# A change to a kernel

A Trainium2 kernel in raw Bass. Each change is traced through the code before it is run; then its result is given, and at the end why.

## The kernel

This version passes the check below. Parts that the changes do not touch are left out, as marked.

~~~python
import concourse.bass as bass
from concourse import mybir
from contextlib import ExitStack
B, D, H, HD = 4, 256, 16, 16
P = 128
G = D // P
TB = 128
CH = 32
NC = TB // CH
N = B * TB
KC = 4
HIST = KC - 1
E, EG, TOPG, TOPK, SCALING = 32, 4, 2, 8, 2.5
EI = 128
SHARED = 2
NS = 16
QB = 32
TILE = 256
EW = 2 * G * EI + D
F32, I32 = mybir.dt.float32, mybir.dt.int32
ALU, ACT, AX = mybir.AluOpType, mybir.ActivationFunctionType, mybir.AxisListType
STEP_MAGIC = 1.5 * 2.0 ** 20
TAKEN = -3.0e38
LOG_EXP = "natural_log_exp_and_others"
TILE_BANKS = {"T": (0,), "GU": (1, 2, 3), "YT": (4,)}
LAG = 2
class Ring:
    def __init__(self, full, empty):
        self.full, self.empty = full, empty
        self.used, self.place, self.turn = [0] * len(full), {}, {}
    def take(self, name, i, banks):
        turn = self.turn.get(banks, 0)
        bank = banks[turn % len(banks)]
        self.turn[banks] = turn + 1
        self.place[name, i] = bank, self.used[bank]
        self.used[bank] += 1
        return self.place[name, i]
    def filled(self, engine, name, i):
        bank, use = self.place[name, i]
        engine.wait_ge(self.full[bank], use + 1)
        return bank
    def emptied(self, engine, name, i):
        bank, use = self.place[name, i]
        engine.wait_ge(self.empty[bank], use + 1)
class Steps:
    def __init__(self, sem):
        self.sem, self.n = sem, 0
    def did(self, instruction):
        instruction.then_inc(self.sem, 1)
        self.n += 1
    def wait(self, engine, back=0):
        engine.wait_ge(self.sem, self.n - back)
def stages(j, NB):
    on = {s: j + ahead for s, ahead in (("A", 2), ("B", 1), ("C", 0), ("P", -1)) if 0 <= j + ahead < NB}
    if "P" in on and (on["P"] + 1) % (NB // 2) == 0:
        on["H"] = on["P"] // (NB // 2)
    return on
def network_kernel(nc, x, wproj, wo, wdelta, wb_state, wgate, wc_state, wshared, wexp, wquant, sel,
                   ident, heads, mean, drow, brow, gbrow, convw, onorm, alog, bdelta, lower, out):
    T = x.shape[1]
# ... lines 61 to 67 stand in the diff
    NQ = -(-NTH // P)
    ROWS = E * CAP + E * TILE
# ... lines 70 to 75 stand in the diff
            return ctx.enter_context(nc.sbuf_tensor(name, shape, dt))
        def sb1(name, shape, dt=F32):
            return first.enter_context(nc.sbuf_tensor(name, shape, dt))
        def sem(name):
            return ctx.enter_context(nc.semaphore(name))
        identity = sb("identity", [P, P])
        w_quant = sb("w_quant", [P, G, D])
        one_col = sb("one_col", [P, 1])
        zero_col = sb("zero_col", [P, 1])
        eps_col = sb("eps_col", [P, 1])
        eps5_col = sb("eps5_col", [P, 1])
        least_col = sb("least_col", [P, 1])
        less_col = sb("less_col", [P, 1])
# ... lines 89 to 95 stand in the diff
        ones_all = sb("ones_all", [P, P])
        macc = sb("macc", [P, NC + 1, E])
        ecap1 = sb("ecap1", [P, E])
        tile_no = sb("tile_no", [P, NQ])
        tab = sb("tab", [P, HALVES, P], I32)
        ztab = sb("ztab", [P, HALVES, E], I32)
        cnt = sb("cnt", [P, E])
        cnt_i = sb("cnt_i", [P, E], I32)
        ntile = sb("ntile", [P, E])
        t_incl = sb("t_incl", [P, E])
        cmp_t = sb("cmp_t", [P, NQ, E])
        mul_t = sb("mul_t", [P, NQ, E])
        tab_f = sb("tab_f", [P, 2, 4])
        zeros = sb("zeros", [P, 2 * D])
        w_delta = sb("w_delta", [P, G, D])
        w_bs = sb("w_bs", [P, G, 2 * NS])
        w_cs = sb("w_cs", [P, D])
        d_diag = sb("d_diag", [P, G, P])
        bias_row = sb("bias_row", [1, 2 * D])
        ones_mean = sb("ones_mean", [P, 2 * NS])
        b_delta = sb("b_delta", [P, G])
        qs = sb("qs", [P, NC * D // QB, 3])
        w_proj = sb1("w_proj", [P, G, 4, D])
        w_o = sb1("w_o", [P, G, D])
        w_gate = sb1("w_gate", [P, G, E])
        w_shared = sb1("w_shared", [P, SHARED, EW])
        ones_head = sb1("ones_head", [P, P])
        gbias_row = sb1("gbias_row", [P, E])
        conv_w = sb1("conv_w", [P, 3, G, KC])
        o_norm = sb1("o_norm", [P, 1])
        lower_tri = sb1("lower_tri", [P, EG, EG])
        eye = sb1("eye", [P, CH])
        caps = sb1("caps", [P, E])
        m_strict = sb1("m_strict", [P, CH])
        m_incl = sb1("m_incl", [P, CH])
        s_mask = sb1("s_mask", [P, 2 * HD])
        par = sb1("par", [P, 2])
        upto = sb1("upto", [P, P])
        before = sb1("before", [P, P])
        x_in = sb1("x_in", [P, NC, D])
        x_res = sb1("x_res", [P, NC, D])
        sq = sb1("sq", [P, 2 * G, N])
        xn = sq[:, 0:G, :].rearrange("p g (c d) -> p (g c) d", d=D)
        xT = sq[:, G:2 * G, :]
        raw = sb1("raw", [P, 3 * G, B, HIST + TB])
        conv = sb1("conv", [P, 3 * G, N])
        beta = sb1("beta", [P, G, N])
        nq = sb1("nq", [P, 2, 2, G, N])
        kne = sb1("kne", [P, 2, G, N])
        kt = sb1("kt", [P, 2, G, B, NC, 2 * HD])
        bv = sb1("bv", [P, 2, G, B, NC, 2 * HD])
        a_c = sb1("a_c", [P, CH, 2 * H])
        tu = sb1("tu", [P, 2, CH, CH])
        tmp = sb1("tmp", [P, 2 * 240])
        tt = sb1("tt", [P, 2, CH, 2 * H])
        pt = sb1("pt", [P, 2, NC, H, CH])
        r_sb = sb1("r_sb", [P, D])
        u_sb = sb1("u_sb", [P, D])
        s_sb = sb1("s_sb", [P, G, B, 2 * HD])
        o = sb1("o", [P, 2, G, NC, B, 2 * HD])
        sq_o = sb1("sq_o", [P, NC * D])
        oT = sb1("oT", [P, G, N])
        o_rs = sb1("o_rs", [P, NC * H])
        xn_r = sb1("xn_r", [P, NR, NC, D])
        xT1 = sb1("xT1", [P, G, N])
        h_s = sb1("h_s", [P, SHARED, N])
        stats, mv, std, off = ({ph: sb1(f"{name}_{ph}", [P, NC] + tail) for ph in ("pre", "route")}
                               for name, tail in (("stats", [6]), ("mv", [2]), ("std", []), ("off", [])))
        scores = sb1("scores", [P, NC, E])
        choice = sb1("choice", [P, NC, E])
        top_g = sb1("top_g", [P, NC, EG, 8])
        gsum = sb1("gsum", [P, NC, EG])
        cmp1 = sb1("cmp1", [P, NC, EG, EG])
        cmp2 = sb1("cmp2", [P, NC, EG, EG])
        gmask = sb1("gmask", [P, NC, EG])
        top8 = sb1("top8", [P, NC, 8])
        left = sb1("left", [P, NC, E])
        wsum = sb1("wsum", [P, NC])
        gw = sb1("gw", [P, NC, E])
        took = sb1("took", [P, NC, E])
        posv = sb1("posv", [P, NC, E])
        qa0, qb0, qc0 = kne[:, 0, 0, :], kne[:, 0, 1, :], kne[:, 1, 0, :]
        silu_s = sq_o[:, 0:N]
        oh1 = sq_o[:].rearrange("p (c k e) -> p c k e", c=NC, k=TOPK)
        first.close()
        NX, NW, NY, NX3, NH = 6, 6, 4, 4, 3
        SL = -(-(NTH + LAG - 30) // (HB - 2))
        xt = sb("xt", [P, NX, 2, D])
        wr = sb("wr", [P, NW, EW])
        xT2 = sb("xT2", [P, NH, G, TILE])
        sg2 = sb("sg2", [P, NH, TILE])
        h2 = sb("h2", [P, NH, TILE])
# ... lines 188 to 193 stand in the diff
        xa = sb("xa", [P, NC, D])
        xq = sb("xq", [P, NC, D])
        xT3 = sb("xT3", [P, G, N])
        sq3 = sb("sq3", [P, 2 * G, N])
        d_all = sb("d_all", [P, TB])
        d_a = sb("d_a", [P, TB])
        d_bx = sb("d_bx", [P, TB])
        hs = sb("hs", [P, TB])
        h_last = sb("h_last", [P, 1])
        qb = sb("qb", [P, NC * D])
        qc = sb("qc", [P, NC * D])
        quantT = sb("quantT", [P, G, N])
        for ph in ("tail", "quant"):
            for room, name, tail in ((stats, "stats", [6]), (mv, "mv", [2]), (std, "std", []), (off, "off", [])):
                room[ph] = sb(f"{name}_{ph}", [P, NC] + tail)
        ps = ctx.enter_context(nc.psum_tensor("ps", [P, 8, 512], F32))
        ST, AP, RU, QP = 3, 4, 6, 7
        s_const = sem("s_const")
        s_x = sem("s_x")
        s_xres = sem("s_xres")
        s_x1st = sem("s_x1st")
        s_xf = [sem(f"s_xf{n}") for n in range(8)]
        s_xe = [sem(f"s_xe{n}") for n in range(8)]
        ring = Ring(s_xf, s_xe)
        PHASES = ("pre", "route", "tail", "quant")
        s_var, s_ln, s_std, s_off, s_xn = ({ph: sem(f"{name}_{ph}") for ph in PHASES}
                                           for name in ("s_var", "s_ln", "s_std", "s_off", "s_xn"))
        s_init = sem("s_init")
        s_aneg = sem("s_aneg")
        s_ready = sem("s_ready")
        s_wqp = sem("s_wqp")
        s_wq = sem("s_wq")
        s_hist = sem("s_hist")
        s_conv = sem("s_conv")
        s_silu = sem("s_silu")
        s_sq = sem("s_sq")
        s_n2s = sem("s_n2s")
        s_nln = sem("s_nln")
        s_norm = sem("s_norm")
        s_kn = sem("s_kn")
        s_prod = sem("s_prod")
        s_kne = sem("s_kne")
        s_ap = sem("s_ap")
        s_apf = sem("s_apf")
        s_tt = sem("s_tt")
        s_r = sem("s_r")
        s_qs = sem("s_qs")
        s_kt = sem("s_kt")
        s_bv = sem("s_bv")
        s_oT = sem("s_oT")
        s_rev = sem("s_rev")
        s_tr = sem("s_tr")
        s_uev = sem("s_uev")
        s_ku = sem("s_ku")
        s_pu = sem("s_pu")
        s_sev = sem("s_sev")
        s_oev = sem("s_oev")
        s_osq = sem("s_osq")
        s_ored = sem("s_ored")
        s_oln = sem("s_oln")
        s_orn = sem("s_orn")
        s_on = sem("s_on")
        s_took = sem("s_took")
# ... lines 257 to 263 stand in the diff
        s_ztab = sem("s_ztab")
        s_zero = sem("s_zero")
        s_ends = [sem(f"s_ends{h}") for h in range(HALVES)]
        s_xt = [sem(f"s_xt{n}") for n in range(NX)]
        s_wr = [sem(f"s_wr{n}") for n in range(NW)]
        s_2s = sem("s_2s")
        s_ys = [sem(f"s_ys{n}") for n in range(NY)]
        s_x3 = [sem(f"s_x3{n}") for n in range(NX3)]
        s_yg = [sem(f"s_yg{n}") for n in range(2)]
        s_comb = sem("s_comb")
        s_spi = sem("s_spi")
        s_sp = sem("s_sp")
        s_da = sem("s_da")
        s_hs = sem("s_hs")
        s_store = sem("s_store")
        s_d3, s_dq = sem("s_d3"), sem("s_dq")
        constants = ((qa0.rearrange("p (o d) -> p o d", d=D), wquant), (identity[:], ident), (a_log[:], alog),
                     (o_norm[:], onorm), (w_proj[:], wproj), (conv_w[:], convw), (ones_head[:], heads),
                     (w_o[:], wo), (w_gate[:], wgate), (gbias_row[:], gbrow), (lower_tri[:], lower),
                     (w_shared[:], wshared), (w_delta[:], wdelta), (w_bs[:], wb_state),
                     (d_diag[:].rearrange("p k d -> p (k d)"), drow), (bias_row[:, 0:D], brow[0:1, :]),
                     (bias_row[:, D:2 * D], brow[0:1, :]),
                     (ones_mean[:], mean), (b_delta[:], bdelta))
        constants += tuple((w_cs[32 * b:32 * b + 32, :], wc_state[32 * b:32 * b + 32, b * D:(b + 1) * D])
# ... lines 288 to 294 stand in the diff
        def by_quadrant(dram, sbuf):
            for b in range(B):
                yield dram[b].rearrange("(c t) d -> t c d", t=CH), sbuf[quad(b)]
        @block.tensor
        def _(pe):
            pe.wait_ge(s_const, ALL_CONST)
            pe.wait_ge(s_ready, 1)
            for g in range(G):
                for n in range(G):
                    last = pe.transpose(ps[:, g, n * P:(n + 1) * P],
                                        qa0[:, n * D + g * P:n * D + (g + 1) * P], identity[:])
                last.then_inc(s_wqp, 1)
            pe.wait_ge(s_wq, 2)
            pe.matmul(ps[:, ST, 0:D], identity[:], zeros[:, 0:D], start=True, stop=True)
            def into(name, i):
                bank, use = ring.take(name, i, TILE_BANKS.get(name, banks))
                if use:
                    pe.wait_ge(s_xe[bank], use)
                return bank
            def done(last, bank):
                last.then_inc(s_xf[bank], 1)
            banks = (0, 1, 2)
            def turn_rows(name, i, src, *gs):
                for g in gs or range(G):
                    bank = into(f"{name}{g}", i)
                    for c in range(NC):
                        last = pe.transpose(ps[:, bank, c * P:(c + 1) * P], src[:, c, g * P:(g + 1) * P],
                                            identity[:])
                    done(last, bank)
            def pairs(i, c):
                pe.wait_ge(s_kne, 2 * (i + 1))
                pe.wait_ge(s_prod, i + 1)
                pe.wait_ge(s_apf, NC * i + c)
                for b in range(B):
                    for e in range(2):
                        for g in range(G):
                            at = slice(b * TB + c * CH, b * TB + (c + 1) * CH)
                            for q in range(4):
                                last = pe.matmul(ps[quad(q), AP + g, b * 128 + e * 64:b * 128 + e * 64 + 64],
                                                 kne[quad(q), e, g, at], nq[quad(q), i % 2, :, g, at],
                                                 start=True, stop=True)
                last.then_inc(s_ap, 1)
            def from_state(j, c):
                n = NC * j + c
                pe.wait_ge(s_prod, j + 1)
                pe.wait_ge(s_sev, n + 1)
                if n:
                    pe.wait_ge(s_uev, n)
                    pe.wait_ge(s_oev, n)
                for kind, bank in ((0, RU), (1, QP)):
                    for g in range(G):
                        for b in range(B):
                            for q in range(4):
                                last = pe.matmul(ps[quad(q), bank, 32 * (4 * g + b):32 * (4 * g + b) + 32],
                                                 nq[quad(q), j % 2, kind, g, b * TB + c * CH:b * TB + (c + 1) * CH],
                                                 s_sb[quad(q), g, b, :], start=kind == 0 or (g == 0 and b == 0),
                                                 stop=kind == 0, skip_group_check=kind == 1)
                    if kind == 0:
# ... lines 353 to 386 left out
            def input_turn(i, g):
                pe.wait_ge(s_xn["pre"], i + 1)
# ... lines 389 to 413 left out
            def route_turn(p, g):
                pe.wait_ge(s_xn["route"], p + 1)
                turn_rows("RT", p, xn_r[:, p % NR], g)
# ... lines 417 to 457 left out
            for j in range(-2, NB + 1):
                on = stages(j, NB)
                a, b_, p = on.get("A"), on.get("B"), on.get("P")
                A, Bs, C, Ps = a is not None, b_ is not None, "C" in on, p is not None
# ... lines 462 to 469 left out
                if Ps:
# ... lines 471 to 481 left out
                if Ps:
# ... lines 483 to 494 left out
                if Ps:
# ... lines 496 to 500 left out
                if Ps:
# ... lines 502 to 504 left out
                if Ps:
# ... lines 506 to 511 left out
                if Ps:
# ... lines 513 to 515 left out
                if Ps:
# ... lines 517 to 536 left out
                if Ps:
# ... lines 538 to 541 left out
                if Ps:
# ... lines 543 to 588 left out
            pe.wait_ge(s_tab, HALVES)
# ... lines 590 to 592 left out
            def delta_turns(i):
                pe.wait_ge(s_xn["tail"], i + 1)
# ... lines 595 to 622 left out
            def quant_turns(i):
                pe.wait_ge(s_xn["quant"], i + 1)
# ... lines 625 to 665 left out
            for i in range(NB):
                if i == HB - 2:
# ... lines 668 to 683 left out
                    slots(2)
                    deltas(i + 1)
                    slots(1)
                    inputs(i + 1)
                    slots(2)
                    means(i + 1)
                slots(SL - 15)
            quant_turns(NB - 1)
            quant_rows(NB - 1, 0, 1)
        @block.sync
        def _(sp):
            for dst, src in constants:
                sp.dma_start(dst, src).then_inc(s_const, 16)
            def load_x(i):
                if i:
                    sp.wait_ge(s_xn["pre"], i)
                for src, dst in by_quadrant(x[:, i * TB:(i + 1) * TB, :], x_in):
                    sp.dma_start(dst, src).then_inc(s_x, 16)
            def load_res(i):
                if i:
                    sp.wait_ge(s_x1, i)
                    sp.dma_start(x1s[i - 1], x_res[:].rearrange("p c d -> p (c d)")).then_inc(s_x1st, 16)
                    sp.wait_ge(s_x1st, 16 * i)
                if i < NB:
                    for src, dst in by_quadrant(x[:, i * TB:(i + 1) * TB, :], x_res):
                        sp.dma_start(dst, src).then_inc(s_xres, 16)
            load_x(0)
            load_x(1)
            load_res(0)
            sp.wait_ge(s_init, 1)
            for h in range(HALVES):
                for n in range(E):
                    sp.dma_start(xs[h][E * CAP + n * TILE:E * CAP + (n + 1) * TILE, :]
                                 .rearrange("(p r) d -> p (r d)", r=2), zeros[:]).then_inc(s_zero, 16)
            def clear_end(h, e):
                sp.wait_ge(s_ztab, h + 1)
                at = sp.value_load(ztab[0:1, h, e:e + 1], min_val=0, max_val=ROWS - TILE)
                sp.dma_start(xs[h][bass.ds(at, TILE), :].rearrange("(p r) d -> p (r d)", r=2), zeros[:])\
                    .then_inc(s_ends[h], 16)
            load_x(2)
            load_x(3)
            for j in range(1, NB + 1):
                if j + 3 < NB:
                    load_x(j + 3)
                load_res(j)
                if j == HB + 1:
                    for e in range(E):
                        clear_end(0, e)
# ... lines 732 to 738 stand in the diff
                if t >= NX:
                    ring.filled(sp, "T", t - NX)
                sp.dma_start(xt[:, t % NX].rearrange("p r d -> p (r d)"),
                             xs[h][bass.ds(at, TILE), :].rearrange("(p r) d -> p (r d)", r=2))\
                    .then_inc(s_xt[t % NX], 16)
                q = 4 + n // P
                e = sp.value_load(tab[q:q + 1, h, n % P:n % P + 1], min_val=0, max_val=E - 1)
                if t >= NW:
                    ring.filled(sp, "YT", t - NW)
                sp.dma_start(wr[:, t % NW, :], wexp[bass.ds(e, 1), :, :].rearrange("o p w -> p (o w)"))\
                    .then_inc(s_wr[t % NW], 16)
# ... lines 750 to 772 stand in the diff
                h = i // HB
                if i % HB == 0:
                    for n in range(NY):
                        pool.wait_ge(s_ys[n], 16 * (-(-(NTH * (h + 1) - n) // NY)))
                for c in range(NC):
                    n = NC * i + c
                    if n >= NG:
                        pool.wait_ge(s_comb, n - NG + 1)
                    for k in range(TOPK):
                        if fetched >= 2:
                            pool.wait_ge(s_yg[fetched % 2], 16 * (fetched // 2))
                        nc.gpsimd.indirect_dma_start(
                            yg[:, n % NG, k, :], None,
                            ys[h][:, :], bass.IndirectOffsetOnAxis(idx_y[:, i, c, k:k + 1], 0))\
                            .then_inc(s_yg[fetched % 2], 16)
                        fetched += 1
        @block.scalar
        def _(act):
            CONV_ORDER = (2, 3, 0, 1, 4, 5)
            def root(ph, i):
                nc.scalar.preload_act_table_set(LOG_EXP)
                act.wait_ge(s_var[ph], NC * (i + 1))
                nc.scalar.activation(std[ph][:], mv[ph][:, :, 1], ACT.Ln, bias=eps5_col[:]).then_inc(s_ln[ph], 1)
                act.wait_ge(s_ln[ph], i + 1)
                nc.scalar.activation(std[ph][:], std[ph][:], ACT.Exp, scale=-0.5).then_inc(s_std[ph], 1)
            def rows(ph, i, dst, src):
                act.wait_ge(s_off[ph], i + 1)
                for c in range(NC):
                    last = nc.scalar.activation(dst[:, c, :], src[:, c, :], ACT.Identity, bias=off[ph][:, c:c + 1],
                                                scale=std[ph][:, c:c + 1])
                last.then_inc(s_xn[ph], 1)
            def input_rows(i):
# ... lines 805 to 813 stand in the diff
                rows("tail", i, xa, x3[:, i % NX3])
            def empty(name, i, dst, func=ACT.Copy, **more):
                bank = ring.filled(act, name, i)
                src = ps[:, bank, :]
                if len(dst.shape) == 3:
                    src = src.rearrange("p (c d) -> p c d", c=dst.shape[1])
                nc.scalar.activation(dst, src, func, **more).then_inc(s_xe[bank], 1)
            act.wait_ge(s_const, ALL_CONST)
            nc.scalar.activation(a_neg[:], a_log[:], ACT.Exp).then_inc(s_aneg, 1)
            for g in range(G):
                act.wait_ge(s_wqp, g + 1)
                nc.scalar.activation(w_quant[:, g, :], ps[:, g, 0:D], ACT.Copy).then_inc(s_wq, 1)
            def key_halves(i):
                act.wait_ge(s_kn, i + 1)
                if i:
                    act.wait_ge(s_ap, NC * i)
                for e in range(2):
                    nc.scalar.activation(kne[:, e], conv[:, G:2 * G, :], ACT.Copy, scale=par[:, e:e + 1])\
                        .then_inc(s_kne, 1)
            def new_rows(j, c):
                n = NC * j + c
                act.wait_ge(s_pu, n + 1)
                if j >= 2:
                    act.wait_ge(s_oT, j - 1)
                nc.scalar.activation(o[:, j % 2, :, c].rearrange("p g b m -> p g (b m)"),
                                     ps[:, QP, 0:D].rearrange("p (g n) -> p g n", g=G), ACT.Copy).then_inc(s_oev, 1)
            def new_values(j, c):
                n = NC * j + c
                act.wait_ge(s_tr, n + 1)
                if n:
                    act.wait_ge(s_pu, n)
                    act.wait_ge(s_ku, n)
                nc.scalar.activation(u_sb[:], ps[:, RU, D:2 * D], ACT.Copy).then_inc(s_uev, 1)
            def history(i):
                nc.scalar.activation(raw[:, :, :, 0:HIST], raw[:, :, :, TB:TB + HIST], ACT.Copy).then_inc(s_hist, 1)
                act.wait_ge(s_hist, i + 1)
            def raws(i, *ns):
                for n in ns:
                    bank = ring.filled(act, f"PROJ{n}", i)
                    if i:
                        act.wait_ge(s_bv, i)
                    by_chunk = ps[:, bank, :].rearrange("p (c b t) -> p b c t", c=NC, b=B)
                    nc.scalar.activation(conv[:, n, :].rearrange("p (b c t) -> p b c t", b=B, c=NC), by_chunk,
                                         ACT.Copy, scale=conv_w[:, n // G, n % G, HIST:])
                    nc.scalar.activation(raw[:, n, :, HIST:].rearrange("p b (c t) -> p b c t", c=NC), by_chunk,
                                         ACT.Copy).then_inc(s_xe[bank], 1)
            def betas(i, *gs):
                act.wait_ge(s_prod, i)
                for g in gs:
# ... lines 863 to 884 left out
                                         bias=least_col[:]).then_inc(s_nln, 1)
                for n in range(2):
                    act.wait_ge(s_nln, 2 * i + n + 1)
                    nc.scalar.activation(sq[:, G * n:G * n + G, :], sq[:, G * n:G * n + G, :], ACT.Exp,
                                         scale=-0.5).then_inc(s_norm, 1)
            def squares(p):
                act.wait_ge(s_oev, NC * (p + 1))
                if p:
                    act.wait_ge(s_idx, p)
                nc.scalar.activation(sq_o[:], o[:, p % 2].rearrange("p g c b m -> p (g c b m)"), ACT.Square).then_inc(s_osq, 1)
            def inverses(p):
                nc.scalar.preload_act_table_set(LOG_EXP)
                act.wait_ge(s_ored, p + 1)
                nc.scalar.activation(o_rs[:], o_rs[:], ACT.Ln, bias=eps_col[:], scale=1.0 / HD).then_inc(s_oln, 1)
                act.wait_ge(s_oln, p + 1)
                nc.scalar.activation(o_rs[:], o_rs[:], ACT.Exp, scale=-0.5).then_inc(s_orn, 1)
            def halves(name, i, dst, *gs):
                for g in gs or range(G):
                    empty(f"{name}{g}", i, dst[:, g, :])
            def sigmoids(p):
                bank = ring.filled(act, "LG", p)
                nc.scalar.activation(scores[:], ps[:, bank, 0:NC * E].rearrange("p (c e) -> p c e", c=NC),
                                     ACT.Sigmoid).then_inc(s_xe[bank], 1)
            def gate(p, n):
                if n:
                    ring.emptied(act, f"SU{n - 1}", p)
                empty(f"SG{n}", p, silu_s, ACT.Silu)
            act.wait_ge(s_ready, 1)
            for j in range(-2, NB + 1):
                on = stages(j, NB)
                a, b_, p = on.get("A"), on.get("B"), on.get("P")
                A, Bs, C, Ps = a is not None, b_ is not None, "C" in on, p is not None
                if Bs:
                    key_halves(b_)
                if Ps:
                    squares(p)
                    inverses(p)
                if A:
                    root("pre", a)
                if C:
                    new_values(j, 0)
                if A:
                    input_rows(a)
                if Ps:
                    root("route", p)
                if A:
                    halves("XT", a, xT, 1)
                    halves("XT", a, xT, 0)
                if Ps:
# ... lines 934 to 939 stand in the diff
                    history(a)
                    raws(a, 3)
                    raws(a, 2)
                    raws(a, 0)
                if Ps:
                    halves("RT", p, xT1, 0)
                if A:
                    raws(a, 5)
                    raws(a, 1)
                if C:
                    new_values(j, 1)
                if Ps:
                    gate(p, 0)
                if A:
                    betas(a, 1)
                if C:
                    new_rows(j, 1)
                if A:
                    silus(a, 0)
                    raws(a, 4)
                if Ps:
                    gate(p, 1)
                    sigmoids(p)
                if A:
                    silus(a, 1)
                if C:
                    new_values(j, 2)
                if A:
                    betas(a, 0)
                if C:
                    new_rows(j, 2)
                if A:
                    silus(a, 2)
                    silus(a, 3)
                    raised(a, 0)
                    raised(a, 1)
                    silus(a, 4)
                    raised(a, 3)
                if C:
                    new_values(j, 3)
                if A:
                    raised(a, 2)
                    norms(a)
                    silus(a, 5)
                if C:
                    new_rows(j, 3)
            def tile_in(t):
                if t >= NH:
# ... lines 988 to 1077 left out
            for i in range(NB):
                if i == HB - 2:
# ... lines 1080 to 1104 left out
        def _(dve):
# ... lines 1106 to 1125 left out
            def quantize(qa, qb, qc, n, st, between=None):
# ... lines 1127 to 1130 left out
                st.did(V.tensor_scalar(qb.bitcast(I32), qa.bitcast(I32), 0x7FFFFFFF, None, ALU.bitwise_and))
# ... lines 1132 to 1144 left out
                st.did(V.tensor_scalar(qc.bitcast(I32), qb.bitcast(I32), 0x7F800000, None, ALU.bitwise_and))
# ... lines 1146 to 1276 left out
            def solve(j0, j1):
                for j in range(j0, j1):
                    rows = CH - 1 - j
                    part = tmp[:, 0:2 * rows * j].rearrange("p (s i k) -> p s i k", s=2, k=j)
                    sT.wait(dve)
                    sT.did(V.tensor_tensor(part, tu[:, :, j + 1:, j:j + 1].broadcast_to([P, 2, rows, j]),
                                           tu[:, :, j:j + 1, 0:j].broadcast_to([P, 2, rows, j]), ALU.mult))
# ... lines 1284 to 1310 left out
            def head_norm(p):
                dve.wait_ge(s_orn, p + 1)
                flat = o[:, p % 2].rearrange("p g c b m -> p (g c b m)")
                rows = flat.rearrange("p (n d) -> p n d", d=HD)
                V.tensor_tensor(rows, rows, o_rs[:].unsqueeze(2).broadcast_to([P, NC * H, HD]), ALU.mult)\
# ... lines 1316 to 1320 left out
            def residual(p):
# ... lines 1322 to 1328 left out
                norm_stats(x_res, "route", sP)
            def route_rows(p):
                offsets("route", p)
# ... lines 1332 to 1349 left out
                st.did(V.tensor_tensor(cmp2[:], cmp2[:], lower_tri[:].unsqueeze(1).broadcast_to([P, NC, EG, EG]),
                                       ALU.mult))
                st.wait(dve)
                st.did(V.tensor_tensor(cmp1[:], cmp1[:], cmp2[:], ALU.add))
                st.wait(dve)
                st.did(V.tensor_reduce(gmask[:], cmp1[:], AX.X, ALU.add))
                st.wait(dve)
                st.did(V.tensor_scalar(gmask[:], gmask[:], float(TOPG), None, ALU.is_lt))
                st.wait(dve)
                grouped = choice[:].rearrange("p c (g s) -> p (c g) s", s=S)
                st.did(V.tensor_tensor(grouped, grouped, gmask[:].rearrange("p c g -> p (c g)").unsqueeze(2)
                                       .broadcast_to([P, NC * EG, S]), ALU.mult))
                st.wait(dve)
                st.did(V.tensor_scalar(choice[:], choice[:], 0.0, None, ALU.add))
                st.wait(dve)
                for c in range(NC):
                    st.did(V.max(top8[:, c, :], choice[:, c, :]))
                for c in range(NC):
                    st.wait(dve, NC - 1)
                    st.did(V.match_replace(left[:, c, :], top8[:, c, :], choice[:, c, :], TAKEN))
                st.wait(dve)
                st.did(V.tensor_scalar(took[:], left[:], TAKEN, None, ALU.is_equal))
                if p:
                    st.did(V.tensor_copy(macc[:, 0, :], macc[:, NC, :]))
                st.wait(dve)
                for c in range(NC):
                    last = V.tensor_tensor(macc[:, c + 1, :], macc[:, c, :], took[:, c, :], ALU.add)
                    if c < NC - 1:
                        st.did(last)
                        st.wait(dve)
                last.then_inc(s_took, 1)
                st.did(V.tensor_tensor(gw[:], took[:], scores[:], ALU.mult))
                st.wait(dve)
                st.did(V.tensor_reduce(wsum[:], gw[:], AX.X, ALU.add))
                st.wait(dve)
                st.did(V.tensor_scalar(wsum[:], wsum[:], 1e-20, None, ALU.add))
                st.wait(dve)
                st.did(V.reciprocal(wsum[:], wsum[:]))
                st.wait(dve)
                st.did(V.scalar_tensor_tensor(gw[:], gw[:], SCALING, wsum[:].unsqueeze(2).broadcast_to([P, NC, E]),
                                              ALU.mult, ALU.mult))
            def positions(p):
                st = sP
                bank = ring.filled(dve, "RK", p)
                V.tensor_tensor(posv[:], ps[:, bank, 0:NC * E].rearrange("p (c e) -> p c e", c=NC),
                                ecap1[:].unsqueeze(1).broadcast_to([P, NC, E]), ALU.add).then_inc(s_xe[bank], 1)
                ring.emptied(dve, "RK", p)
                st.did(V.tensor_tensor(posv[:], posv[:], took[:], ALU.mult))
                st.wait(dve)
# ... lines 1399 to 1405 stand in the diff
                st.did(V.tensor_tensor(oh1, oh1, gw[:].unsqueeze(2).broadcast_to([P, NC, TOPK, E]), ALU.mult))
                st.wait(dve)
                V.tensor_reduce(wsel[:, p], oh1, AX.X, ALU.add).then_inc(s_idx, 1)
            def gated(p, n):
                ring.emptied(dve, f"SG{n}", p)
                bank = ring.filled(dve, f"SU{n}", p)
                V.tensor_tensor(h_s[:, n, :], silu_s, ps[:, bank, :], ALU.mult).then_inc(s_xe[bank], 1)
            def shared_rows(p):
                dve.wait_ge(s_xn["route"], p + 1)
                row = x_res[:].rearrange("p (m two) d -> p m (two d)", two=2)
                for m in range(2):
                    bank = ring.filled(dve, f"SD{m}", p)
                    V.tensor_tensor(row[:, m], row[:, m], ps[:, bank, :], ALU.add).then_inc(s_xe[bank], 1)
                ring.emptied(dve, "SD0", p)
                ring.emptied(dve, "SD1", p)
                dve.sem_inc(s_x1, 1)
            def tables(h):
                st = sP
                bank = ring.filled(dve, "CN", h)
                V.tensor_copy(cnt[:], ps[:, bank, 0:E]).then_inc(s_xe[bank], 1)
                st.did(V.memset(macc[:, NC, :], 0.0))
                ring.emptied(dve, "CN", h)
                V.scalar_tensor_tensor(ztab[:, h], cnt[:], -1.0, ecap1[:], ALU.add, ALU.add).then_inc(s_ztab, 1)
                st.did(V.tensor_scalar(cnt_i[:], cnt[:], float(TILE - 1), None, ALU.add))
                st.wait(dve)
                st.did(V.tensor_scalar(cnt_i[:], cnt_i[:], 8, None, ALU.logical_shift_right))
                st.wait(dve)
                st.did(V.tensor_copy(ntile[:], cnt_i[:]))
                st.did(V.memset(steps_y[:, h, 0:1], 0.0))
                st.wait(dve, 1)
                st.did(V.tensor_scalar(steps_y[:, h, 1:], ntile[:, 0:E - 1], float(TILE), -float(CAP),
                                       ALU.mult, ALU.add))
                st.did(V.tensor_tensor_scan(t_incl[:], ones_all[:, 0:E], ntile[:], zero_col[:], ALU.mult, ALU.add))
                st.wait(dve)
                upto = t_incl[:].unsqueeze(1).broadcast_to([P, NQ, E])
                st.did(V.tensor_tensor(cmp_t[:], upto, tile_no[:].unsqueeze(2).broadcast_to([P, NQ, E]), ALU.is_le))
                st.wait(dve)
                st.did(V.tensor_reduce(tab_f[:, 1, 0:NQ], cmp_t[:], AX.X, ALU.add))
                st.did(V.tensor_tensor(mul_t[:], cmp_t[:], upto, ALU.mult))
                st.wait(dve)
                st.did(V.tensor_reduce(tab_f[:, 0, 0:NQ], mul_t[:], AX.X, ALU.max))
                st.wait(dve)
                st.did(V.tensor_tensor(tab_f[:, 0, 0:NQ], tile_no[:], tab_f[:, 0, 0:NQ], ALU.subtract))
                st.wait(dve)
                st.did(V.tensor_scalar(tab_f[:, 0, 0:NQ], tab_f[:, 0, 0:NQ], float(TILE), None, ALU.mult))
                st.wait(dve)
                st.did(V.scalar_tensor_tensor(tab_f[:, 0, 0:NQ], tab_f[:, 1, 0:NQ], float(CAP), tab_f[:, 0, 0:NQ],
                                              ALU.mult, ALU.add))
                st.wait(dve)
# ... lines 1455 to 1458 left out
                dve.sem_inc(s_tab, 1)
            for j in range(-2, NB + 1):
                on = stages(j, NB)
                a, b_, p = on.get("A"), on.get("B"), on.get("P")
                A, Bs, C, Ps = a is not None, b_ is not None, "C" in on, p is not None
                if C:
                    right_side(j, 0)
                if Ps:
# ... lines 1467 to 1469 left out
                if Ps:
# ... lines 1471 to 1477 left out
                if Ps:
# ... lines 1479 to 1483 left out
                if Ps:
# ... lines 1485 to 1502 left out
                if Ps:
# ... lines 1504 to 1512 left out
                if Ps:
# ... lines 1514 to 1518 left out
                if Ps:
# ... lines 1520 to 1525 left out
                if Ps:
# ... lines 1527 to 1533 left out
                if Ps:
# ... lines 1535 to 1540 left out
            def rows_of_y(p):
                h = p // HB
                st = s3
                shape = [P, NC, TOPK, E]
                st.did(V.tensor_tensor(oh2[:], pos8[:, p].unsqueeze(3).broadcast_to(shape),
# ... lines 1546 to 1552 left out
                V.scalar_tensor_tensor(idx_y[:, p], sum2[:], -1.0, pos8[:, p], ALU.add, ALU.add)\
# ... lines 1554 to 1573 left out
            def combine(i, c, k0=0, k1=TOPK):
                n = NC * i + c
                for way in range(2):
                    dve.wait_ge(s_yg[way], 16 * TOPK // 2 * (n + 1))
# ... lines 1578 to 1580 left out
                for k in range(k0, k1):
# ... lines 1582 to 1585 left out
                    if k < TOPK - 1:
                        s3.did(last)
                if k1 == TOPK:
                    last.then_inc(s_comb, 1)
            def combine_between(i, c):
                combine(i, c, 0, TOPK // 2)
                slots(1)
                combine(i, c, TOPK // 2)
# ... lines 1594 to 1619 left out
            def quant_rows(i):
# ... lines 1621 to 1625 left out
                quantize(xq[:].rearrange("p c d -> p (c d)"), qb[:], qc[:], NC * D // QB, sQ, slots)\
                    .then_inc(s_xn["quant"], 1)
# ... lines 1628 to 1638 left out
            for i in range(NB):
                if i == HB - 2:
# ... lines 1641 to 1662 left out
                if i < HB - 2:
                    slots(SL - 21)
            add("QO", NB - 1)
def kernel(**inputs):
# ... lines 1667 to 1682 left out
    def rows(v):
        return np.ascontiguousarray(np.broadcast_to(v, (P,) + v.shape))
    arrays = {
# ... lines 1686 to 1704 left out
        "drow": rows(a["L1_attn_D"]),
        "brow": rows(a["L1_ffn_bias"]),
        "gbrow": rows(a["L0_ffn_gate_bias"]),
# ... lines 1708 to 1712 left out
        "lower": rows(np.tril(np.ones((EG, EG), np.float32), -1)),
    }
    nc = bacc.Bacc("TRN2", target_bir_lowering=False, num_devices=1)
    aps = {n: nc.dram_tensor(f"in_{n}", v.shape, mybir.dt.from_np(v.dtype), kind="ExternalInput").ap()
           for n, v in arrays.items()}
    out = nc.dram_tensor("out", a["L0_attn_x"].shape, F32, kind="ExternalOutput").ap()
# ... lines 1719 to 1721 left out
~~~

## The check

Each version is built for the chip and then run in the instruction-level simulator with its race detector on. The run must end, and the outputs must be finite and agree with the reference within bounds. A version can fail by a data race, a semaphore race, a deadlock, NaN or inf, wrong values, a read of memory that it has not written, or a refusal by the build. The simulator fills memory that was never written with NaN and refuses most reads of bytes that still belong to an earlier tile. The race detector takes semaphore waits and drains, with what follows from them, as order. Queue order serves between TensorE's matmuls and transposes, except in the row-tile case below; on another engine it does not order a compute instruction's write after an earlier compute instruction's read, whatever the distance. It also counts as data races, when nothing orders them, two engines on one PSUM bank and 32-partition quadrant, reads included; two matmuls from different row tiles of one tiling mode into one bank and quadrant; and two Pool instructions in which different Q7 cores both read or both write the same 16 partitions, the cores being counted from each operand's start partition. A wait on an engine's compute instruction covers its earlier compute instructions. Most reads of SBUF or PSUM bytes last written under another tensor's name are refused, padding included.

## Change 1, to the kernel above

~~~diff
--- before.py
+++ after.py
@@ -61,7 +61,7 @@
     NB = T // TB
     HALVES = 2
     HB = NB // HALVES
-    NR = 3
+    NR = 2
     CAP = B * T // HALVES + TILE
     NTH = B * T // HALVES * TOPK // TILE + E - 1
     NT = HALVES * NTH
@@ -70,6 +70,7 @@
     xs = [nc.dram_tensor(f"scr_xs{h}", [ROWS, D], F32, kind="Internal").ap() for h in range(HALVES)]
     ys = [nc.dram_tensor(f"scr_ys{h}", [NTH * TILE, D], F32, kind="Internal").ap() for h in range(HALVES)]
     x1s = nc.dram_tensor("scr_x1", [NB, P, NC * D], F32, kind="Internal").ap()
+    xns = nc.dram_tensor("scr_xn", [NB - HB, P, NC * D], F32, kind="Internal").ap()
     with ExitStack() as ctx:
         first = ctx.enter_context(ExitStack())
         def sb(name, shape, dt=F32):
@@ -89,7 +90,7 @@
         a_neg = sb("a_neg", [P, 1])
         a_log = sb("a_log", [P, 1])
         wsel = sb("wsel", [P, NB, NC, TOPK])
-        idx = sb("idx", [P, NR, NC, TOPK], I32)
+        idx = sb("idx", [P, NB, NC, TOPK], I32)
         idx_y = sb("idx_y", [P, NB, NC, TOPK], I32)
         pos8 = sb("pos8", [P, NB, NC, TOPK])
         steps_y = sb("steps_y", [P, HALVES, E])
@@ -188,6 +189,7 @@
         y2 = sb("y2", [P, NY, 2, D])
         oh2 = sb("oh2", [P, NC, TOPK, E])
         sum2 = sb("sum2", [P, NC, TOPK])
+        late = sb("late", [P, 2, NC, D])
         NG = 6
         yg = sb("yg", [P, NG, TOPK, D])
         x3 = sb("x3", [P, NX3, NC, D])
@@ -257,7 +259,9 @@
         s_idx = sem("s_idx")
         s_idx_y = sem("s_idx_y")
         s_x1 = sem("s_x1")
-        s_scat = sem("s_scat")
+        s_scat = [sem(f"s_scat{n}") for n in range(2)]
+        s_xr = sem("s_xr")
+        s_late = sem("s_late")
         s_dA, s_dB, s_dP, s_dT = (sem(f"s_d{n}") for n in "ABPT")
         s_tabf = sem("s_tabf")
         s_tab = sem("s_tab")
@@ -288,7 +292,7 @@
                            for b in range(B))
         ALL_CONST = 16 * len(constants)
         CHUNKS = NC * NB
-        SENT = 16 * NC * TOPK
+        SENT = 16 * NC * TOPK // 2
         block = ctx.enter_context(nc.Block())
         def quad(b):
             return slice(32 * b, 32 * b + 32)
@@ -732,7 +736,8 @@
             sp.wait_ge(s_tab, HALVES)
             sp.wait_ge(s_zero, 16 * HALVES * E)
             sp.wait_ge(s_ends[0], 16 * E)
-            sp.wait_ge(s_scat, SENT * HB)
+            for way in range(2):
+                sp.wait_ge(s_scat[way], SENT * HB)
             def load_tile(t):
                 h, n = t // NTH, t % NTH
                 at = sp.value_load(tab[n // P:n // P + 1, h, n % P:n % P + 1], min_val=0, max_val=ROWS - TILE)
@@ -750,23 +755,41 @@
             for t in range(NT):
                 if t == NTH:
                     sp.wait_ge(s_ends[1], 16 * E)
-                    sp.wait_ge(s_scat, SENT * NB)
+                    for way in range(2):
+                        sp.wait_ge(s_scat[way], SENT * NB)
                 load_tile(t)
                 if t % 4 == 3 and t < 4 * E:
                     clear_end(1, t // 4)
             sp.wait_ge(s_store, 64 * NB)
         @block.gpsimd
         def _(pool):
-            for i in range(NB):
-                pool.wait_ge(s_idx, i + 1)
+            def scatter(i, rows, under_way):
                 for c in range(NC):
                     for k in range(TOPK):
-                        sent = (NC * i + c) * TOPK + k
-                        if sent:
-                            pool.wait_ge(s_scat, 16 * sent)
+                        n = (NC * i + c) * TOPK + k
+                        landed = n - under_way
+                        if landed >= 0:
+                            pool.wait_ge(s_scat[landed % 2], 16 * (landed // 2 + 1))
                         nc.gpsimd.indirect_dma_start(
-                            xs[i // HB][:, :], bass.IndirectOffsetOnAxis(idx[:, i % NR, c, k:k + 1], 0),
-                            xn_r[:, i % NR, c, :], None).then_inc(s_scat, 16)
+                            xs[i // HB][:, :], bass.IndirectOffsetOnAxis(idx[:, i, c, k:k + 1], 0),
+                            rows[:, c, :], None).then_inc(s_scat[n % 2], 16)
+            def load_rows(i):
+                pool.wait_ge(s_xr, 16 * (i - HB + 1))
+                nc.gpsimd.dma_start(late[:, i % 2].rearrange("p c d -> p (c d)"), xns[i - HB]).then_inc(s_late, 16)
+            for i in range(HB):
+                pool.wait_ge(s_idx, i + 1)
+                scatter(i, xn_r[:, i % NR], 1)
+            pool.wait_ge(s_idx, NB)
+            pool.wait_ge(s_tab, HALVES)
+            pool.wait_ge(s_xr, 16 * (NB - HB))
+            load_rows(HB)
+            for i in range(HB, NB):
+                for way in range(2):
+                    pool.wait_ge(s_scat[way], SENT * i)
+                if i + 1 < NB:
+                    load_rows(i + 1)
+                pool.wait_ge(s_late, 16 * (i - HB + 1))
+                scatter(i, late[:, i % 2], 2)
             pool.wait_ge(s_idx_y, NB)
             fetched = 0
             for i in range(NB):
@@ -805,9 +828,15 @@
                 act.wait_ge(s_prod, i)
                 rows("pre", i, xn, x_in)
             def route_rows(p):
-                if p >= NR:
-                    act.wait_ge(s_scat, SENT * (p - NR + 1))
+                if NR <= p < HB + NR:
+                    for way in range(2):
+                        act.wait_ge(s_scat[way], SENT * (p - NR + 1))
+                elif p >= NR:
+                    act.wait_ge(s_xr, 16 * (p - NR - HB + 1))
                 rows("route", p, xn_r[:, p % NR], x_res)
+            def keep_rows(p):
+                act.wait_ge(s_xn["route"], p + 1)
+                act.dma_start(xns[p - HB], xn_r[:, p % NR].rearrange("p c d -> p (c d)")).then_inc(s_xr, 16)
             def tail_rows(i):
                 if i:
                     ring.filled(act, "XT31", i - 1)
@@ -934,6 +963,8 @@
                     route_rows(p)
                 if C:
                     new_rows(j, 0)
+                if Ps and p >= HB:
+                    keep_rows(p)
                 if Ps:
                     halves("RT", p, xT1, 1)
                 if A:
@@ -1399,7 +1430,7 @@
                 for c in range(NC):
                     st.did(V.max(pos8[:, p, c, :], posv[:, c, :]))
                 st.wait(dve)
-                st.did(V.tensor_scalar(idx[:, p % NR], pos8[:, p], -1.0, None, ALU.add))
+                st.did(V.tensor_scalar(idx[:, p], pos8[:, p], -1.0, None, ALU.add))
                 st.did(V.tensor_tensor(oh1, posv[:].unsqueeze(2).broadcast_to([P, NC, TOPK, E]),
                                        pos8[:, p].unsqueeze(3).broadcast_to([P, NC, TOPK, E]), ALU.is_equal))
                 st.wait(dve)
~~~

### Trace

1. The diff, in order:
   - `NR` goes 3 to 2, shrinking `xn_r`.
   - DRAM `xns` is new.
   - `idx` is indexed by `NB` blocks.
   - SBUF `late` is new, with two slots.
   - `s_scat` becomes two semaphores; `s_xr` and `s_late` are new.
   - `SENT` is halved, per way.
   - SP waits both ways, at the first tile and at `t == NTH`.
   - Pool scatters the first half from `xn_r` with one under way. It loads the second half from `xns` into `late` and scatters with two under way.
   - ACT's `route_rows` waits change, and `keep_rows` stores `xn_r` to `xns`, called after `new_rows(j, 0)`.
   - DVE writes `idx[:, p]`.

2. Sizes. `NC*TOPK` = 32 scatters a block, 16 on each way, so `SENT` = 16*16 = 256. T is not printed. `HB = NB // 2`, and the body uses `i == HB - 2`, so the second half holds several blocks. NB = 16, HB = 8 serves as the example.

3. Does a scatter wait name exactly one landing? With `under_way` 1, n = 0 gives landed = -1 and no wait. n = 1 waits `s_scat[0] >= 16`, n = 2 waits `s_scat[1] >= 16`, and n = 255 waits way 0 for 16*128 = 2048. Never are two DMAs of one way in flight. At i = 8 both ways are waited to 256*8 = 2048. With `under_way` 2, n = 256 waits way 0 for 16*128 = 2048, already there; n = 258 waits 2064, which is scatter 256. Each way still has one in flight. These counts are exact.

4. Do two scatters in flight write the same rows of `xs[1]`? Positions are the rank of a token in its expert plus the expert's base, and one token's eight experts differ, so rows are distinct by construction. The passing code also leaves `clear_end(0, e)` unordered with scatters into `xs[0]`, with both using run-time addresses; disjoint rows therefore settle it. Plain copies have no read-modify-write hazard here.

5. Reuse of `xn_r` in the first half. `route_rows(2)` waits both ways for 256*1, so block 0's scatters are done. At p = HB + 1 = 9 the wait is 256*8: block 7, the last direct user of slot 1. Block 8 at slot 0 waits 256*7, covering block 6. The transition is right.

6. Reuse of `xn_r` in the second half. `keep_rows(8)` waits `s_xn["route"] >= 9` and issues a copy with `.then_inc(s_xr, 16)`. One loop trip later `keep_rows(9)` issues another, with no wait on `s_xr` between. `route_rows(10)` then executes `act.wait_ge(s_xr, 16 * (10 - 2 - 8 + 1))`, which is 16. By then copies 8 and 9 have both been issued on ACT and both increment `s_xr`.

7. Can that 16 be made of increments from both copies? The Trainium skill's DMA page says completion is not FIFO per issuing engine, that each SDMA engine posts its own +1, and that two DMAs in flight sharing one semaphore can let the wait for the earlier one pass before it has fully landed. Between `keep_rows(8)` and `keep_rows(9)`, ACT performs many compute instructions and waits, but no printed wait depends on copy 8. Pool's first wait on `s_xr` is for all eight, 128, and comes after `s_idx >= NB`, so it gives ACT nothing at this point. The suspicion stands: the wait for 16 can be met by part of copy 9. In elapsed time a whole trip lies between the copies, so the values may well be right, but the order is missing. At the last block, p = 15, the wait is 96 with seven copies issued: the same shape.

8. `late` on Pool. Before the loop, `load_rows(8)` increments `s_late`. In trip i = 8, after the scatter waits of 2048, `load_rows(9)` is issued: its `s_xr` wait for 32 is already covered by the 128. Only then comes `pool.wait_ge(s_late, 16)`. Nothing waits for load 8 before load 9 starts, so two loads share `s_late` in flight, nearly back to back if the scatters had already landed. Middle trip i = 11: the previous wait was for 48. Load 11 was issued in trip 10, load 12 is issued now, and the wait is 64. Last trip i = 15 issues no further load, and its wait of 128 is the total, which is exact. Trip 8 has the ambiguous wait.

9. Does slot parity rescue this? `late[:, i % 2]` separates the memory of the two loads, but the semaphore is one. A wait satisfied by part of load 9 lets scatter 8 read slot 0 before load 8 ends, so unordered data follows as a second consequence. Slot overwrite is sound: `load_rows(i + 1)` comes after all scatters of block i - 1.

10. Reading `xns`: Pool waits `s_xr >= 128`, the total of eight copies, before any load, so those reads are ordered with the writes.

11. Where does `late` lie? From the start of the released region it is preceded by 12288 + 18432 + 6144 + 3072 + 3072 + 8192 + 4096 + 128 = 55424 bytes, ending at 63616. In the first region that range is about `conv` and `beta`. Their last use is in block NB - 1's preparation, upstream of the final tables; Pool waits `s_tab >= 2`. DMA writes every byte before a scatter reads it. Growth is about 10 KB in the second phase, whose listed tensors stay well below the roughly 208 KiB usable.

12. Deadlock? ACT needs scatters of the first half only, and Pool's gate on `s_idx`, `s_tab` and `s_xr` is fed by engines that no longer need second-half scatters. SP reaches `t == NTH` while Pool proceeds independently. No cycle appears.

13. Weighing. The riskiest places are the shared counts `s_xr` and `s_late`, where a wait for an older DMA can be met by a newer one's increments. ACT's wait at block HB + 2 comes first, and Pool's at the first late block repeats the fault. Values may come out correct when loads finish in order, but the race detector should report the semaphore ambiguity first, before any data race derived from it.

Verdict before the run: it fails with a semaphore race (chance of passing: 10 in 100).

### Result

The version failed with a semaphore race.

~~~text
SemaphoreRace: Activation (I-45346) waits for semaphore $181 s_xr >= 16, which can be met by Activation (I-45054) (incremented it to 16) and also by Activation (I-45205) (incremented it to 32): on hardware the wait may pass after either.
~~~

## Trying a fix

Step 6 found it: I-45346 is the wait for 16 in `route_rows(HB + 2)`; I-45054 and I-45205 are the copies of `keep_rows(HB)` and `keep_rows(HB + 1)` feeding `s_xr`. Step 8's `s_late` slip is the same. Each transfer must start only after its predecessor's full count.

~~~diff
--- before.py
+++ after.py
@@ -787,7 +787,7 @@
                 for way in range(2):
                     pool.wait_ge(s_scat[way], SENT * i)
+                pool.wait_ge(s_late, 16 * (i - HB + 1))
                 if i + 1 < NB:
                     load_rows(i + 1)
-                pool.wait_ge(s_late, 16 * (i - HB + 1))
                 scatter(i, late[:, i % 2], 2)
             pool.wait_ge(s_idx_y, NB)
@@ -836,4 +836,6 @@
                 rows("route", p, xn_r[:, p % NR], x_res)
             def keep_rows(p):
+                if p > HB:
+                    act.wait_ge(s_xr, 16 * (p - HB))
                 act.wait_ge(s_xn["route"], p + 1)
                 act.dma_start(xns[p - HB], xn_r[:, p % NR].rearrange("p c d -> p (c d)")).then_inc(s_xr, 16)
~~~

Copy p starts after copies HB to p - 1 have landed, so increments that a wait on `s_xr` does not count follow those it counts. Load i + 1 starts after the wait for load i and before `scatter(i)`, keeping the overlap. No size changes, and no copy depends on a later one, so no deadlock cycle arises. The remaining risk is a fault hidden so far: the reused memory under `late` and the moved tensors, or two scatters under way into `xs[1]`. Chance of passing: 82 in 100.

The patched version passed the check.

The run confirms that the patched lines remove the race; it did not test the `s_late` hunk alone, and the patched version was not run on a chip. The fault is cured with more order than needed. "Each transfer must start only after its predecessor's full count" is too strong: one semaphore per slot would also identify the copies. Two `xns` copies, or two `late` loads, can no longer overlap each other; load i + 1 can still overlap `scatter(i)`.

## Why change 1 failed

A wait names one DMA only if no later DMA's increments can help to meet its count. The rule comes from the race message and from the Trainium skill's DMA page: completion is not FIFO per issuing engine.

Before the change, neither `xns` nor `late` existed, and the DMAs that read `xn_r` were counted on `s_scat` alone, where Pool waited for each scatter before it issued the next.

By that page a chip is exposed too: if the newer copy's engine completions fill the count, `rows("route", ...)` may overwrite `xn_r` bytes that the older copy has not read. This version was not run on a chip.

The trace in hindsight. The trace's verdict was right, and steps 6 and 7 decided it.

The ambiguity of `s_late` in step 8's trip i = 8 is real. In the patched version load 9 is issued only after the wait for 16, so the count then identifies load 8.

Step 11's sizes are all printed, but its last uses of `conv` and `beta`, like step 4's distinct rows, rest partly on left-out lines; the patched version keeps both the placement and the rows, and passed. NB = 16 was an example.

To carry over. When a change adds a stream of DMAs on one semaphore, list how many are issued before each intermediate wait. If a second can be in flight when the wait names only the first, and nothing makes the second start after the first's full count, the count does not identify the first, even on one issuing engine.
